# Degree-normalised propagation over the count matrix: node vectors split into two scaled fp16 parts instead of three bf16 parts, with the Vector chain and its link counts reworked

A Trainium2 kernel in raw Bass, reviewed for correctness before it was run.

## The reference

~~~python
import numpy as np
import jax
import jax.numpy as jnp
def _softmax(x, axis=-1):
    return jax.nn.softmax(x, axis=axis)
def _gelu(x):
    return jax.nn.gelu(x, approximate=True)
def _silu(x):
    return jax.nn.silu(x)
def _sigmoid(x):
    return jax.nn.sigmoid(x)
def _layernorm(x, axis=-1, eps=1e-05):
    m = jnp.mean(x, axis=axis, keepdims=True)
    v = jnp.var(x, axis=axis, keepdims=True)
    return (x - m) / jnp.sqrt(v + eps)
def _scatter_add(tgt, idx, src, axis=0):
    return tgt.at[idx].add(src)
def _segment_sum(src, seg, n):
    return jax.ops.segment_sum(src, seg, n)
kernel_name = 'mk_gnn_preln_d2_gnn_r8_6e089a'
def setup_inputs(seed: int=0):
    np.random.seed(seed)
    _w = jnp.asarray
    def _rec_inputs():
        import jax
        import jax.numpy as jnp
        _gk = jax.random.key(seed)
        x = -0.0007083 + 1.001 * jax.random.normal(jax.random.fold_in(_gk, 1), (6250, 48), jnp.float32)
        src = jax.random.randint(jax.random.fold_in(_gk, 2), (200000,), 0, 6250, jnp.int32)
        dst = jax.random.randint(jax.random.fold_in(_gk, 3), (200000,), 0, 6250, jnp.int32)
        _o = jnp.argsort(dst, stable=True)
        src = src[_o]
        dst = dst[_o]
        edge_attr_40 = jax.random.uniform(jax.random.fold_in(_gk, 12), (200000, 40), jnp.float32, 0.0, 1)
        edge_weight = jax.random.uniform(jax.random.fold_in(_gk, 14), (200000,), jnp.float32, 0.0, 6.99999)
        node_type_119 = jax.random.randint(jax.random.fold_in(_gk, 15), (6250,), 0, 119, jnp.int32)
        node_vec = jax.random.uniform(jax.random.fold_in(_gk, 16), (6250,), jnp.float32, 0.0, 1.49999)
        return (x, src, dst, edge_attr_40, edge_weight, node_type_119, node_vec)
    x, src, dst, edge_attr_40, edge_weight, node_type_119, node_vec = _rec_inputs()
    def _L0_gnn_setup():
        import jax, jax.numpy as jnp
        import numpy as np
        CUTOFF = 6.0
        LN_EPS = 1e-05
        key = jax.random.key(seed)
        ks = jax.random.split(key, 16)
        N, E, H, R, NEL, G = (6250, 100000, 48, 40, 119, 32)
        inp = {'h': jax.random.normal(ks[0], (N, H), jnp.float32), 'edge_index': jax.random.randint(ks[1], (2, E), 0, N, jnp.int64), 'edge_attr': jax.random.uniform(ks[2], (E, R), jnp.float32), 'distances': jax.random.uniform(ks[3], (E,), jnp.float32) * 7.0, 'atom_z': jax.random.randint(ks[4], (N,), 0, NEL, jnp.int64), 'node_mult': jax.random.uniform(ks[5], (N,), jnp.float32) + 0.5, 'batch': jnp.zeros((N,), jnp.int64), 'W1': jax.random.normal(ks[6], (H, R), jnp.float32) / np.sqrt(R), 'b1': jax.random.normal(ks[7], (H,), jnp.float32) * 0.01, 'W2': jax.random.normal(ks[8], (H, H), jnp.float32) / np.sqrt(H), 'b2': jax.random.normal(ks[9], (H,), jnp.float32) * 0.01, 'emb': jax.random.normal(ks[10], (NEL, G), jnp.float32) * 0.01, 'adaptW': jax.random.normal(ks[11], (G, G), jnp.float32) * 0.01, 'gamma': jnp.ones((H,), jnp.float32), 'beta': jnp.zeros((H,), jnp.float32)}
        return inp
    _L0_gnn_all = _L0_gnn_setup()
    _L0_gnn_in = {k: v for k, v in _L0_gnn_all.items() if k in ('W1', 'b1', 'W2', 'b2', 'emb', 'adaptW', 'gamma', 'beta')}
    del _L0_gnn_all
    def _L1_gnn_setup():
        import jax, jax.numpy as jnp
        import numpy as np
        N = 12500
        E = 200000
        D = 48
        K = 5
        ALPHA = 0.8
        key = jax.random.key(seed)
        k1, k2 = jax.random.split(key)
        x = jax.random.normal(k1, (N, D), dtype=jnp.float32)
        edge_index = jax.random.randint(k2, (2, E), 0, N, dtype=jnp.int32)
        return {'x': x, 'edge_index': edge_index}
    _L1_gnn_all = _L1_gnn_setup()
    _L1_gnn_in = {k: v for k, v in _L1_gnn_all.items() if k in ()}
    del _L1_gnn_all
    return {'x': x, 'src': src, 'dst': dst, 'edge_attr_40': edge_attr_40, 'edge_weight': edge_weight, 'node_type_119': node_type_119, 'node_vec': node_vec, 'L0_gnn_W1': _L0_gnn_in['W1'], 'L0_gnn_b1': _L0_gnn_in['b1'], 'L0_gnn_W2': _L0_gnn_in['W2'], 'L0_gnn_b2': _L0_gnn_in['b2'], 'L0_gnn_emb': _L0_gnn_in['emb'], 'L0_gnn_adaptW': _L0_gnn_in['adaptW'], 'L0_gnn_gamma': _L0_gnn_in['gamma'], 'L0_gnn_beta': _L0_gnn_in['beta']}
def reference(x, src, dst, edge_attr_40, edge_weight, node_type_119, node_vec, L0_gnn_W1, L0_gnn_b1, L0_gnn_W2, L0_gnn_b2, L0_gnn_emb, L0_gnn_adaptW, L0_gnn_gamma, L0_gnn_beta):
    import jax
    import jax.numpy as jnp
    def _L0_gnn_ref(h, edge_index, edge_attr, distances, atom_z, node_mult, batch, W1, b1, W2, b2, emb, adaptW, gamma, beta):
        import jax, jax.numpy as jnp
        import numpy as np
        CUTOFF = 6.0
        LN_EPS = 1e-05
        src, dst = (edge_index[0], edge_index[1])
        N = h.shape[0]
        gate = jax.nn.silu(edge_attr @ W1.T + b1) @ W2.T + b2
        ei = emb[atom_z[src]]
        ej = emb[atom_z[dst]]
        adapt_logit = jnp.sum(ei * (ej @ adaptW.T), axis=-1, keepdims=True)
        gate = gate + adapt_logit
        cw = jnp.where(distances < CUTOFF, 0.5 * (jnp.cos(jnp.pi * distances / CUTOFF) + 1.0), 0.0)
        mj = node_mult[dst]
        msg = gate * h[dst] * (cw * mj)[:, None]
        agg = jax.ops.segment_sum(msg, src, num_segments=N)
        tot = jax.ops.segment_sum(mj, src, num_segments=N)
        agg = agg / jnp.clip(tot, 1e-08, None)[:, None]
        x = h + agg
        mu = jnp.mean(x, axis=-1, keepdims=True)
        var = jnp.mean(jnp.square(x - mu), axis=-1, keepdims=True)
        return (x - mu) / jnp.sqrt(var + LN_EPS) * gamma + beta
    def _L1_gnn_ref(x, edge_index):
        import jax, jax.numpy as jnp
        import numpy as np
        N = 12500
        E = 200000
        D = 48
        K = 5
        ALPHA = 0.8
        n = x.shape[0]
        loops = jnp.arange(n, dtype=edge_index.dtype)
        row = jnp.concatenate([edge_index[0], loops])
        col = jnp.concatenate([edge_index[1], loops])
        deg = jax.ops.segment_sum(jnp.ones(row.shape, x.dtype), col, num_segments=n)
        dinv = jnp.where(deg > 0, jax.lax.rsqrt(deg), jnp.zeros((), x.dtype))
        w = dinv[row] * dinv[col]
        def step(h, _):
            m = jax.ops.segment_sum(w[:, None] * h[row], col, num_segments=n)
            h = (1.0 - ALPHA) * m + ALPHA * x
            return (h, None)
        h, _ = jax.lax.scan(step, x, None, length=K)
        return h
    edge_index = jnp.stack([src, dst])
    batch0 = jnp.zeros((6250,), jnp.int32)
    h = jnp.maximum(_layernorm(x, axis=-1), 0.0)
    x = x + _L0_gnn_ref(h, edge_index, edge_attr_40, edge_weight, node_type_119, node_vec, batch0, L0_gnn_W1, L0_gnn_b1, L0_gnn_W2, L0_gnn_b2, L0_gnn_emb, L0_gnn_adaptW, L0_gnn_gamma, L0_gnn_beta)
    h = jnp.maximum(_layernorm(x, axis=-1), 0.0)
    x = x + _L1_gnn_ref(h, edge_index)
    return x
_drawn_inputs = setup_inputs
def setup_inputs(seed=0):
    import zlib
    import numpy as np
    out = dict(_drawn_inputs(seed))
    spreads = {'L0_gnn_gamma': (1.0, 0.2), 'L0_gnn_beta': (0.0, 0.1)}
    factors = {'edge_attr_40': 5.164,
     'edge_weight': 4.252,
     'node_vec': 5.912,
     'L0_gnn_b1': 185.517,
     'L0_gnn_b2': 64.0,
     'L0_gnn_emb': 64.0,
     'L0_gnn_adaptW': 64.0}
    for name, (base, spread) in spreads.items():
        noise = np.random.default_rng([zlib.crc32(name.encode()), seed]).standard_normal(out[name].shape)
        drawn = base * np.exp(spread * noise) if base else spread * noise
        out[name] = jnp.asarray(drawn.astype(out[name].dtype))
    for name, factor in factors.items():
        out[name] = (out[name] * factor).astype(out[name].dtype)
    return out
~~~

## The kernel before

This version passed the check below.

Parts that the change does not touch are left out, as marked.

~~~python
from contextlib import ExitStack
import concourse.bass as bass
from concourse import mybir
F32 = mybir.dt.float32
BF16 = mybir.dt.bfloat16
I32 = mybir.dt.int32
I16 = mybir.dt.int16
F16 = mybir.dt.float16
F8 = mybir.dt.float8e4
ALU = mybir.AluOpType
ACT = mybir.ActivationFunctionType
AX = mybir.AxisListType
P = 128
N = 6250
E = 200000
H = 48
R = 40
NEL = 119
G = 32
TE = 125
LO = N // TE
HT = 8
HE = HT * TE
BT = 2 * HT
NB = E // (BT * TE)
T = E // TE
GW = H + 1 + NEL
ACC_ROWS = 6400
NTAB = HT
K = 5
GN = 8
GT = 3
HG = 4
NG = HG * E // HE
QG = 7
FINE = 16
ALPHA = 0.8
CUTOFF = 6.0
LN_EPS = 1e-5
PI = 3.141592653589793
ROUND = 12582912.0
def build(nc, x, src, dst, edge_attr, edge_weight, node_type, node_vec, W1, b1, W2, b2, emb, adaptW,
          gamma, beta, out):
    node_tab = nc.dram_tensor("node_tab", (N, GW), F32).ap()
    node_parts = nc.dram_tensor("node_parts", (N + P, 3 * GW), BF16).ap()
    y_tab = nc.dram_tensor("y_tab", (N, H), F32).ap()
    logit_tab = nc.dram_tensor("logit_tab", (NEL, NEL), F32).ap()
    msg_acc = [nc.dram_tensor(f"msg_acc{i}", (ACC_ROWS, H + 1), F32).ap() for i in range(NTAB)]
    prop_acc = [nc.dram_tensor(f"prop_acc{i}", (ACC_ROWS, H), F32).ap() for i in range(NTAB)]
    src_rows = nc.dram_tensor("src_rows", (T, TE), I16).ap()
    dst_rows = nc.dram_tensor("dst_rows", (T, TE), I16).ap()
    hi_rows = nc.dram_tensor("hi_rows", (T, TE), BF16).ap()
    code_pairs = nc.dram_tensor("code_pairs", (E + GT * P, 2), F32).ap()
    first_edges = nc.dram_tensor("first_edges", (QG * P,), I32).ap()
    counts = nc.dram_tensor("counts", (TE + 1, NG * GN * LO // 2), I16).ap()
    sum_tab = nc.dram_tensor("sum_tab", (N, H + 1), F32).ap()
    with ExitStack() as ctx:
        def sb(name, shape, dt=F32):
            return ctx.enter_context(nc.sbuf_tensor(name, shape, dt))
        def sem(name):
            return ctx.enter_context(nc.semaphore(name))
# ... lines 62 to 92 left out
        stat = sb("stat", [TE, 4, LO])
        dinv = sb("dinv", [TE, LO])
        src_i = sb("src_i", [P, T], I32)
        dst_i = sb("dst_i", [P, T], I32)
# ... lines 97 to 106 left out
        def layer_norm(v, xin, y, sq):
            def bc(a):
                return a.unsqueeze(2).to_broadcast([TE, LO, H])
            link(v.tensor_reduce(stat[:, 0, :], xin, AX.X, ALU.add))
            link(v.tensor_scalar(stat[:, 1, :], stat[:, 0, :], 1.0 / H, None, ALU.mult))
            link(v.tensor_tensor(y, xin, bc(stat[:, 1, :]), ALU.subtract))
            link(v.tensor_tensor(sq, y, y, ALU.mult))
            link(v.tensor_reduce(stat[:, 2, :], sq, AX.X, ALU.add))
# ... lines 115 to 124 left out
        with ExitStack() as setup:
            def ssb(name, shape, dt=F32):
                return setup.enter_context(nc.sbuf_tensor(name, shape, dt))
# ... lines 128 to 155 left out
            ps_row = setup.enter_context(nc.psum_tensor("ps_row", [P, 2, 4, P], F32))
            ps_q = setup.enter_context(nc.psum_tensor("ps_q", [P, 512], F32))
            ps_l = setup.enter_context(nc.psum_tensor("ps_l", [P, 512], F32))
            ps_first = setup.enter_context(nc.psum_tensor("ps_first", [P, 4, 512], F32))
# ... lines 160 to 167 left out
            WEIGHTS = 12
            with nc.allow_non_contiguous_dma(reason="weights of a few KB, transposed once"), nc.Block() as block:
# ... lines 170 to 230 left out
                def _(a):
# ... lines 232 to 254 left out
                    a.activation(near[:, :], wt_c[:, :], ACT.Sin, bias=half_pi[0:TE, :],
                                 scale=-PI / CUTOFF).then_inc(sined, 1)
                    root(a, 1)
                    a.wait_ge(loaded_weights, 16 * WEIGHTS)
# ... lines 259 to 285 left out
                def _(v):
# ... lines 287 to 304 left out
                    link(v.tensor_copy(dst_c[:, :], dst_i[0:TE, :]))
                    link(v.tensor_scalar(near[:, :], src_c[:, :], (TE - 1) / 2, 1.0 / TE, ALU.subtract, ALU.mult))
                    link(v.tensor_scalar(lo_c[:, :], near[:, :], ROUND, ROUND, ALU.add, ALU.subtract))
                    link(v.scalar_tensor_tensor(hi_c[:, :], lo_c[:, :], -float(TE), src_c[:, :], ALU.mult, ALU.add))
                    v.sem_inc(cols_ready, 1)
# ... lines 310 to 322 left out
                    for c in range(QG + 1):
                        link(v.tensor_scalar(below[:, :].rearrange("p (a b) -> p a b", a=4), ps_first[:, :, 0:T // 4],
                                             group_node[:, c:c + 1], 0.0, ALU.is_lt, ALU.add,
                                             accum_out=tiles_below[:, c:c + 1]))
                    link(v.tensor_scalar(tile_at[:, :], tiles_below[:, :], 1.0, 0.0, ALU.subtract, ALU.max))
                    link(v.tensor_copy(tile_at_i[:, :], tile_at[:, :]))
                    v.sem_inc(tile_known, 1)
# ... lines 330 to 333 left out
                    v.tensor_scalar(window_col[:, :], ps_l[:, 128:128 + NB], part_idx[:, :], None, ALU.add)
                    link(v.tensor_tensor(window_f[:, 1, :], window_f[:, 1, :], window_f[:, 0, :], ALU.subtract))
                    link(v.tensor_reduce(window_f[:, 0, 0:1], window_f[:, 1, :], AX.X, ALU.max))
                    link(v.tensor_scalar(flags[0:1, 2:3], window_f[:, 0, 0:1], float(P), None, ALU.is_ge))
# ... lines 338 to 344 left out
                    v.sem_inc(first_known, 1)
                    link(v.tensor_tensor(below[:, 0:QG], first_at[:, 1:QG + 1], first_at[:, 0:QG], ALU.subtract))
                    link(v.tensor_reduce(tiles_below[:, 0:1], below[:, 0:QG], AX.X, ALU.max))
                    link(v.tensor_scalar(flags[:, 1:2], tiles_below[:, 0:1], float(GT * P), None, ALU.is_gt))
# ... lines 349 to 366 left out
        with ExitStack() as splitting:
            part = [splitting.enter_context(nc.sbuf_tensor(f"part{k}", [TE, LO, GW], BF16)) for k in range(3)]
            part_ready, parts_out = sem("part_ready"), sem("parts_out")
            with nc.Block() as block:
# ... lines 371 to 379 left out
                def _(v):
                    for k in range(3):
                        v.tensor_copy(part[k][:, :, :], rows[:, :, :]).then_inc(part_ready, 1)
                        v.wait_ge(part_ready, k + 1)
                        if k < 2:
                            link(v.tensor_tensor(rows[:, :, :], rows[:, :, :], part[k][:, :, :], ALU.subtract))
        def cols(a, h, parts=TE):
            return a[0:parts, bass.ds(h * HT, HT)]
        def bc(a):
            return a.unsqueeze(2).to_broadcast([TE, LO, H])
        def branches(flag_at, usual, other):
            with nc.Block() as block:
# ... lines 392 to 405 left out
        with ExitStack() as nodes:
            tabs = nodes.enter_context(nc.sbuf_tensor("tabs", [TE, 2, LO * (H + 1)], F32))
            summed = nodes.enter_context(nc.sbuf_tensor("summed", [TE, LO * (H + 1)], F32))
            agg = nodes.enter_context(nc.sbuf_tensor("agg", [TE, LO, H + 1], F32))
            work = nodes.enter_context(nc.sbuf_tensor("work", [TE, LO, H], F32))
            sq1 = nodes.enter_context(nc.sbuf_tensor("sq1", [TE, LO, H], F32))
            last_row = nodes.enter_context(nc.sbuf_tensor("last_row", [TE, LO, LO], F8))
            last_row_f = nodes.enter_context(nc.sbuf_tensor("last_row_f", [TE, LO, LO], F32))
            biggest = nodes.enter_context(nc.sbuf_tensor("biggest", [TE, 1], F32))
            ps_flag = nodes.enter_context(nc.psum_tensor("ps_flag", [P, 512], F32))
# ... lines 416 to 418 left out
            with nc.Block() as block:
# ... lines 420 to 444 left out
                def _(v):
# ... lines 446 to 457 left out
                    v.wait_ge(root_done, roots[0])
                    link(v.reciprocal(dinv[:, :], stat[:, 1, :]))
                    for i in range(NTAB):
                        v.wait_ge(tabs_in[i % 2], 16 * (i // 2 + 1))
# ... lines 462 to 482 left out
def layer1_windows(nc, env):
# ... lines 484 to 491 left out
    def sb(name, shape, dt=F32):
        return mine.enter_context(nc.sbuf_tensor(name, shape, dt))
    def psum(name, shape):
        return mine.enter_context(nc.psum_tensor(name, shape, F32))
# ... lines 496 to 517 left out
    hi_iota = sb("hi_iota", [P, TE, HG * GT], BF16)
    code_iota = sb("code_iota", [P, GN * LO], F16)
    hi_hot = sb("hi_hot", [P, 2, TE + 1, HG * GT], BF16)
    code_hot = sb("code_hot", [P, 2, HG * GT, GN * LO], BF16)
# ... lines 522 to 525 left out
    RB = 3
    assert HG == 4
    def ps_bank(k):
        return ps_mlp if k == 2 else ps_count
    loads = [sem("w_loads_even"), sem("w_loads_odd")]
    pairs_in = [sem("w_pairs_in_even"), sem("w_pairs_in_odd")]
# ... lines 532 to 539 left out
    NH = 2 * NB
    ADDS = 16 * HT // 2
    LOADS = 16 * 5
    LINKS = 2
    def sync(sp):
        def load(b, par, first):
# ... lines 546 to 553 left out
            for keys, rows_dram, parts in ((src_keys, src_rows, TE), (hi_keys, hi_rows, TE), (dst_keys, dst_rows, P)):
                sp.dma_start(keys[:, par, :], rows_dram[bass.ds(h * HT, HT), :].rearrange("t e -> (t e)")
                             .partition_broadcast(parts)).then_inc(loads[par], 16)
            at = sp.value_load(window_row[0:1, bass.ds(b, 1)], min_val=0, max_val=N - 1)
            sp.dma_start(window[:, par, :, :].rearrange("p k f -> p (k f)"), node_parts[bass.ds(at, P), :]
                         ).then_inc(loads[par], 16)
            if not first:
                sp.wait_ge(code_ready, h - 1)
                sp.sem_inc(passed, 1)
            for k in range(HG):
                at = sp.value_load(first_row[0:1, bass.ds(h * HG + k, 1)], min_val=0, max_val=E)
                sp.dma_start(pair_in[:, par, k, :, :].rearrange("p i c -> p (i c)"),
                             code_pairs[bass.ds(at, GT * P), :].rearrange("(p i) c -> p (i c)", p=P)
                             ).then_inc(pairs_in[par], 16)
        load(0, 0, True)
# ... lines 569 to 685 left out
    def scalar(a):
# ... lines 687 to 697 left out
        def gates(b, par):
# ... lines 699 to 701 left out
            for i in range(HT):
                m = a.activation(gate[:, par, i, :], ps_gate[0:TE, H * i:H * i + H], ACT.Identity,
                                 bias=adapt_cw[:, par, i:i + 1], scale=cw_c[:, bass.ds(h * HT + i, 1)])
            m.then_inc(gate_sb, 1)
        def combined(b, par):
# ... lines 707 to 749 left out
    def vector(v):
# ... lines 751 to 754 left out
        link(v.tensor_scalar(target[:, :, :].rearrange("p a i -> p (a i)"), zeros[:, 0:2 * HT], trash[:, :], None,
                             ALU.add))
        link(v.tensor_scalar(src_less[:, :], src_c[:, :], trash[0:TE, :], None, ALU.subtract))
        def edge_columns(b, par):
            v.wait_ge(loads[par], LOADS * b + LOADS)
# ... lines 760 to 763 left out
        def half(b, par, first):
            h = 2 * b + par
            n = [0]
            def inner(ins):
                n[0] += 1
                ins.then_inc(dve_half, 1)
                v.wait_ge(dve_half, h * LINKS + n[0])
            if not first:
                v.wait_ge(sum_mm, h - 1)
# ... lines 773 to 783 left out
            v.wait_ge(z_read, h + 1)
            inner(v.scalar_tensor_tensor(firsts[:, par, :], count[:, par, :], 1.0, cols(src_less, h), ALU.is_equal,
                                         ALU.mult))
            if not first:
# ... lines 788 to 792 left out
            for i in range(HT):
                m = v.scalar_tensor_tensor(junk_z[:, i, :], free_idx[0:TE, 0:NEL], ztype[:, par, i:i + 1],
                                           ps_row[0:TE, i // RB, GW * (i % RB) + H + 1:GW * (i % RB + 1)],
                                           ALU.is_equal, ALU.mult, accum_out=adapt[:, par, i:i + 1])
            inner(m)
            v.tensor_tensor(adapt_cw[:, par, :], adapt[:, par, :], cols(cw_c, h), ALU.mult).then_inc(adapt_ready, 1)
            if par == 0 or not isinstance(b, int) or b + 1 < NB:
                edge_columns(b + par, 1 - par)
            v.wait_ge(pairs_in[par], 16 * HG * b + 16 * HG)
            v.tensor_tensor(code_in[:, par, :, :], pair_in[:, par, :, :, 0],
                            group_code[:, bass.ds(h * HG, HG)].unsqueeze(2).to_broadcast([P, HG, GT]), ALU.subtract)
            v.tensor_copy(hi_in[:, par, :, :], pair_in[:, par, :, :, 1]).then_inc(code_ready, 1)
            v.wait_ge(code_ready, h + 1)
# ... lines 806 to 820 left out
            m.then_inc(msg_ready, 1)
            assert n[0] == LINKS
        edge_columns(0, 0)
        half(0, 0, True)
# ... lines 825 to 830 left out
    mine.close()
    return {"sync": sync, "gpsimd": gpsimd, "tensor": tensor, "scalar": scalar, "vector": vector}
def layer1_edges(nc, env):
    sem, link, cols, sp_passed = (env[k] for k in ("sem", "link", "cols", "sp_passed"))
# ... lines 835 to 840 left out
    def sb(name, shape, dt=F32):
        return mine.enter_context(nc.sbuf_tensor(name, shape, dt))
# ... lines 843 to 863 left out
    ps_attr = mine.enter_context(nc.psum_tensor("g_ps_attr", [P, 512], F32))
    ps_hid = mine.enter_context(nc.psum_tensor("g_ps_hid", [P, 512], F32))
    ps_gate = mine.enter_context(nc.psum_tensor("g_ps_gate", [P, 2, 512], F32))
    ps_z = mine.enter_context(nc.psum_tensor("g_ps_z", [P, 2, 512], F32))
    ps_sum = mine.enter_context(nc.psum_tensor("g_ps_sum", [P, 2, 512], F32))
# ... lines 869 to 878 left out
    NH = 2 * NB
    ADDS = 16 * HT // 2
    LINKS = 3
# ... lines 882 to 1011 left out
    def vector(v):
        v.memset(hid[2 * H:2 * H + 1, :, :], 1.0)
        v.memset(sums[:, :, :, :], 0.0)
        link(v.tensor_scalar(target[:, :, :].rearrange("p a i -> p (a i)"), zeros[:, 0:2 * HT], trash[:, :], None, ALU.add))
        link(v.tensor_scalar(src_less[:, :], src_c[:, :], trash[0:TE, :], None, ALU.subtract))
        def half(h, par, first, b):
            n = [0]
            def inner(ins):
                n[0] += 1
                ins.then_inc(dve_half, 1)
                v.wait_ge(dve_half, h * LINKS + n[0])
            v.wait_ge(loads[par], 48 * b + 48)
            if not first:
# ... lines 1025 to 1034 left out
            v.wait_ge(same_ready, h + 1)
            inner(v.scalar_tensor_tensor(firsts[:, par, :], count[:, par, :], 1.0, cols(src_less, h), ALU.is_equal,
                                         ALU.mult))
            if not first:
# ... lines 1039 to 1050 left out
            for i in range(HT):
                m = v.scalar_tensor_tensor(junk_z[:, i, :], free_idx[0:TE, 0:NEL], ztype[:, par, i:i + 1],
                                           gat[0:TE, par, i, H + 1:GW], ALU.is_equal, ALU.mult,
                                           accum_out=adapt[:, par, i:i + 1])
            inner(m)
            v.wait_ge(gate_mm, h + 1)
            for i in range(HT):
# ... lines 1058 to 1061 left out
            v.tensor_copy(msg[:, par, :, H:H + 1], gat[0:TE, par, :, H:H + 1])
            inner(v.tensor_tensor(msg[:, par, :, 0:H], raw[:, :, :],
                                  cols(cw_c, h).unsqueeze(2).to_broadcast([TE, HT, H]), ALU.mult))
            v.sem_inc(msg_ready, 1)
            assert n[0] == LINKS
        half(0, 0, True, 0)
        half(1, 1, True, 0)
# ... lines 1069 to 1071 left out
    mine.close()
    return {"sync": sync, "gpsimd": gpsimd, "tensor": tensor, "scalar": scalar, "vector": vector}
def propagate_edges(nc, env):
    (sem, root, link, bc, cols) = (env[k] for k in ("sem", "root", "link", "bc", "cols"))
    (dst_c, dst_rows, src_i, prop_acc, y_tab, zeros, tri, trash, xn, hn, dinv, stat, out) = (
        env[k] for k in ("dst_c", "dst_rows", "src_i", "prop_acc", "y_tab", "zeros", "tri", "trash", "xn",
                         "hn", "dinv", "stat", "out"))
    NH = 2 * NB
    QT = HT // 4
    mine = ExitStack()
    def sb(name, shape, dt=F32):
        return mine.enter_context(nc.sbuf_tensor(name, shape, dt))
# ... lines 1084 to 1089 left out
    ps_sum = mine.enter_context(nc.psum_tensor("e_ps_sum", [P, 2, 512], F32))
    yn = mine.enter_context(nc.sbuf_tensor("yn_e", [TE, LO, H], F32))
    acc = mine.enter_context(nc.sbuf_tensor("acc_e", [TE, LO, H], F32))
    tabs = mine.enter_context(nc.sbuf_tensor("tabs_e", [TE, 2, LO, H], F32))
# ... lines 1094 to 1098 left out
    tabs_in, tab_read = [sem("p_tabs_even"), sem("p_tabs_odd")], sem("p_tab_read")
    y_ready, y_stored, rezeroed, node_step, first_ready, stored, out_ready = (
        sem("y_ready"), sem("y_stored"), sem("rezeroed"), sem("node_step"), sem("first_ready"), sem("stored"),
        sem("out_ready"))
    NODE = 5
    def sync(sp):
# ... lines 1105 to 1116 left out
        def between(s):
# ... lines 1118 to 1133 left out
            sp.sem_inc(env["sp_passed"], 1)
            sp.dma_start(y_tab.rearrange("(j p) f -> p j f", p=TE), yn[:, :, :]).then_inc(y_stored, 16)
            sp.wait_ge(rezeroed, (s + 1) * (16 * NTAB))
            sp.wait_ge(y_stored, s * 16 + 32)
            sp.sem_inc(env["sp_passed"], 1)
        sp.wait_ge(y_ready, 1)
        sp.dma_start(y_tab.rearrange("(j p) f -> p j f", p=TE), yn[:, :, :]).then_inc(y_stored, 16)
        edges(0)
        between(0)
        with sp.Fori(1, K + 1) as s:
            edges(s)
            between(s)
        sp.wait_ge(out_ready, 1)
        sp.dma_start(out.rearrange("(j p) f -> p j f", p=TE), xn[:, :, :]).then_inc(stored, 16)
        sp.wait_ge(stored, 16)
# ... lines 1149 to 1154 left out
                g = s * NH + h
                if not first:
                    p.wait_ge(sum_mm, g - 1)
                p.sem_inc(pool_passed, 1)
                p.tensor_copy(gat_idx[:, par, :], cols(src_i, h, P)).then_inc(idx_copied, 1)
                p.wait_ge(idx_copied, g + 1)
                p.sem_inc(pool_passed, 1)
                for i in range(HT):
                    p.indirect_dma_start(gat_y[:, par, i, :], None, y_tab,
                                         bass.IndirectOffsetOnAxis(ap=gat_idx[:, par, i:i + 1], axis=0)
                                         ).then_inc(gathered[par][i // QT], 16)
            def scatter(h, par, first):
                g = s * NH + h
                p.wait_ge(sum_sb, g + 2)
                p.wait_ge(target_ready, g + 1)
                for q in range(4):
                    if not first:
                        p.wait_ge(added[q], g * (16 * QT))
                    p.sem_inc(pool_passed, 1)
                    for i in range(QT * q, QT * (q + 1)):
                        p.indirect_dma_start(prop_acc[i], bass.IndirectOffsetOnAxis(ap=target[:, par, i:i + 1], axis=0),
                                             sums_y[:, par, i, :], None, compute_op=ALU.add
                                             ).then_inc(added[q], 16)
            gather(0, 0, True)
            gather(1, 1, True)
            scatter(0, 0, True)
            with p.Fori(1, NB) as b:
                gather(2 * b, 0, False)
                scatter(2 * b - 1, 1, False)
                gather(2 * b + 1, 1, False)
                scatter(2 * b, 0, False)
            scatter(NH - 1, 1, False)
        edges(0)
        with p.Fori(1, K + 1) as s:
            edges(s)
    def tensor(t):
        def edges(s):
            def combine(h, par, b, first):
                g = s * NH + h
                t.wait_ge(same_ready, g + 1)
                for q in range(4):
                    t.wait_ge(gathered[par][q], (s * NB + b + 1) * (16 * QT))
                if not first:
                    t.wait_ge(sum_sb, g)
                for i in range(HT):
                    m = t.matmul(ps_sum[0:TE, par, H * i:H * (i + 1)], same[:, par, i, :], gat_y[0:TE, par, i, :],
                                 start=True, stop=True)
                m.then_inc(sum_mm, 1)
            combine(0, 0, 0, True)
            combine(1, 1, 0, True)
            with t.Fori(1, NB) as b:
                combine(2 * b, 0, b, False)
                combine(2 * b + 1, 1, b, False)
        t.sem_inc(sum_sb, 1)
        edges(0)
        with t.Fori(1, K + 1) as s:
            edges(s)
    def scalar(a):
        def edges(s):
            def back(h, par):
                a.wait_ge(sum_mm, s * NH + h + 1)
                a.wait_ge(target_ready, s * NH + h + 1)
                a.activation(sums_y[0:TE, par, :, :], ps_sum[0:TE, par, 0:HT * H]
                             .rearrange("p (i f) -> p i f", f=H), ACT.Copy).then_inc(sum_sb, 1)
            with a.Fori(0, NB) as b:
                back(2 * b, 0)
                back(2 * b + 1, 1)
        edges(0)
        root(a, 5)
        with a.Fori(1, K + 1) as s:
            edges(s)
    def vector(v):
        def edges(s):
            def half(h, par, first):
                g = s * NH + h
                v.wait_ge(keys[par], (s * NH + (h - par)) * 8 + 16)
                if not first:
                    v.wait_ge(sum_mm, g - 1)
                for i in range(HT):
                    m = v.scalar_tensor_tensor(same[:, par, i, :], key_rows[:, par, TE * i:TE * i + TE],
                                               dst_c[:, bass.ds(h * HT + i, 1)], tri[0:TE, :], ALU.is_equal,
                                               ALU.mult, accum_out=count[:, par, i:i + 1])
                m.then_inc(same_ready, 1)
                v.wait_ge(same_ready, g + 1)
                v.scalar_tensor_tensor(firsts[:, par, :], count[:, par, :], 1.0, cols(dst_less, h), ALU.is_equal,
                                       ALU.mult).then_inc(first_ready, 1)
                v.wait_ge(first_ready, g + 1)
                if not first:
                    for q in range(4):
                        v.wait_ge(added[q], (g - 1) * (16 * QT))
                v.tensor_scalar(target[0:TE, par, :], firsts[:, par, :], trash[0:TE, :], None, ALU.add
                                ).then_inc(target_ready, 1)
            half(0, 0, True)
            half(1, 1, True)
            with v.Fori(1, NB) as b:
                half(2 * b, 0, False)
                half(2 * b + 1, 1, False)
        def collect(s):
            for i in range(NTAB):
                v.wait_ge(tabs_in[i % 2], s * (16 * NTAB // 2) + 16 * (i // 2 + 1))
                if i == 0:
                    m = v.tensor_copy(acc[:, :, :], tabs[:, 0, :, :])
                else:
                    v.wait_ge(tab_read, s * NTAB + i)
                    m = v.tensor_tensor(acc[:, :, :], acc[:, :, :], tabs[:, i % 2, :, :], ALU.add)
                m.then_inc(tab_read, 1)
            v.wait_ge(tab_read, s * NTAB + NTAB)
        v.memset(sums_y[:, :, :, :], 0.0)
        link(v.tensor_scalar(target[:, :, :].rearrange("p a i -> p (a i)"), zeros[:, 0:2 * HT], trash[:, :], None,
                             ALU.add))
        link(v.tensor_scalar(dst_less[:, :], dst_c[:, :], trash[0:TE, :], None, ALU.subtract))
        v.memset(yn[:, :, :], 1.0).then_inc(y_ready, 1)
        edges(0)
        collect(0)
        link(v.tensor_scalar(stat[:, 0, :].unsqueeze(2), acc[:, :, 0:1], 1.0, None, ALU.add))
        v.sem_inc(env["root_asked"], 1)
        v.wait_ge(env["root_done"], 5)
        link(v.reciprocal(dinv[:, :], stat[:, 1, :]))
        v.wait_ge(y_stored, 16)
        v.tensor_tensor(yn[:, :, :], hn[:, :, :], bc(dinv[:, :]), ALU.mult).then_inc(y_ready, 1)
        with v.Fori(1, K + 1) as s:
            edges(s)
            collect(s)
            n = [0]
            def step(ins):
                n[0] += 1
                ins.then_inc(node_step, 1)
                v.wait_ge(node_step, (s - 1) * NODE + n[0])
            step(v.tensor_tensor(acc[:, :, :], acc[:, :, :], yn[:, :, :], ALU.add))
            step(v.tensor_tensor(acc[:, :, :], acc[:, :, :], bc(dinv[:, :]), ALU.mult))
            step(v.tensor_scalar(acc[:, :, :], acc[:, :, :], 1.0 - ALPHA, None, ALU.mult))
            step(v.scalar_tensor_tensor(acc[:, :, :], hn[:, :, :], ALPHA, acc[:, :, :], ALU.mult, ALU.add))
            v.wait_ge(y_stored, s * 16 + 16)
            step(v.tensor_tensor(yn[:, :, :], acc[:, :, :], bc(dinv[:, :]), ALU.mult))
            v.sem_inc(y_ready, 1)
            assert n[0] == NODE
        v.tensor_tensor(xn[:, :, :], xn[:, :, :], acc[:, :, :], ALU.add).then_inc(out_ready, 1)
    mine.close()
    return {"sync": sync, "gpsimd": gpsimd, "tensor": tensor, "scalar": scalar, "vector": vector}
def propagate_counts(nc, env):
    sem, link, bc = env["sem"], env["link"], env["bc"]
    counts, xn, hn, dinv, out = (env[k] for k in ("counts", "xn", "hn", "dinv", "out"))
    mine = ExitStack()
    def sb(name, shape, dt=F32):
        return mine.enter_context(nc.sbuf_tensor(name, shape, dt))
    RING = 5
    PARTS = ((0, 3), (3, 5))
    IT = LO // RING
    CH = TE * LO
    chunk = sb("chunk", [TE, RING, TE, LO], F8)
    y3 = sb("y3", [TE, 2, LO, 3 * H], BF16)
    yn = sb("yn", [TE, LO, H])
    more = sb("more", [TE, LO, H])
    scale = sb("scale", [TE, 2, LO])
    t1, t2 = sb("t1", [TE, 3, H]), sb("t2", [TE, 3, H])
    ps = mine.enter_context(nc.psum_tensor("ps_prop", [P, RING, 512], F32))
    chunk_in = [sem(f"chunk_in{i}") for i in range(RING)]
    chunk_mm, ps_read, y_ready, c_step, out_ready, out_stored = (
        sem("chunk_mm"), sem("ps_read"), sem("c_y_ready"), sem("c_step"), sem("c_out_ready"), sem("c_out_stored"))
    NP = len(PARTS) * IT
    LINKS, LAST_LINKS = 8, 3
    def sync(sp):
        def load(step, it, first):
            for i in range(RING):
                if not first:
                    sp.wait_ge(chunk_mm, (step * IT + it - 1) * RING + i + 1)
                    sp.sem_inc(env["sp_passed"], 1)
                sp.dma_start(chunk[:, i, :, :].rearrange("p m j -> p (m j)").bitcast(I16),
                             counts[0:TE, bass.ds(it * (RING * CH // 2) + i * (CH // 2), CH // 2)]
                             ).then_inc(chunk_in[i], 16)
        load(0, 0, True)
        with sp.Fori(1, IT) as it:
            load(0, it, False)
        with sp.Fori(1, K) as step:
            with sp.Fori(0, IT) as it:
                load(step, it, False)
        sp.wait_ge(out_ready, NP)
        sp.dma_start(out.rearrange("(j p) f -> p j f", p=TE), yn[:, :, :]).then_inc(out_stored, 16)
        sp.wait_ge(out_stored, 16)
    def tensor(t):
        def chunks(step, par, it, first, start):
            n = step * IT + it
            for i in range(RING):
                part = 0 if i < PARTS[0][1] else 1
                t.wait_ge(chunk_in[i], n * 16 + 16)
                if not first:
                    t.wait_ge(ps_read, (n - 1) * 2 + part + 1)
                t.sem_inc(env["pe_passed"], 1)
                for j in range(LO):
                    if start and i == 0 and j % RING in (PARTS[0][0], PARTS[1][0]):
                        t.wait_ge(y_ready, step * NP + j // RING * 2 + (j % RING > 0) + 1)
                        t.sem_inc(env["pe_passed"], 1)
                    m = t.matmul(ps[0:TE, i, 0:3 * H], chunk[:, i, :, j], y3[:, par, j, :], start=(j == 0),
                                 stop=(j == LO - 1))
                m.then_inc(chunk_mm, 1)
        def one_step(step, par, first):
            chunks(step, par, 0, first, True)
            with t.Fori(1, IT) as it:
                chunks(step, par, it, False, False)
        one_step(0, 0, True)
        with t.Fori(0, (K - 1) // 2) as pair:
            one_step(2 * pair + 1, 1, False)
            one_step(2 * pair + 2, 0, False)
    def vector(v):
        def split(par, q, n, link_to):
            at = bass.ds(q, n)
            hi, mid, lo = (y3[:, par, at, H * k:H * k + H] for k in range(3))
            link_to(v.tensor_copy(hi, yn[:, at, :]))
            link_to(v.tensor_tensor(t1[:, 0:n, :], yn[:, at, :], hi, ALU.subtract))
            link_to(v.tensor_copy(mid, t1[:, 0:n, :]))
            link_to(v.tensor_tensor(t2[:, 0:n, :], t1[:, 0:n, :], mid, ALU.subtract))
            return v.tensor_copy(lo, t2[:, 0:n, :])
        def parts(step, par, it, last):
            for part, (a, b) in enumerate(PARTS):
                n, count = b - a, [0]
                number = (step * IT + it) * 2 + part
                q = it * RING + a
                at = bass.ds(q, n)
                def inner(ins):
                    count[0] += 1
                    ins.then_inc(c_step, 1)
                    v.wait_ge(c_step, (K - 1) * NP * LINKS + (it * 2 + part) * LAST_LINKS + count[0] if last
                              else number * LINKS + count[0])
                v.wait_ge(chunk_mm, (step * IT + it) * RING + b)
                inner(v.tensor_tensor(t1[:, 0:n, :], ps[0:TE, a:b, 0:H], yn[:, at, :], ALU.add))
                inner(v.tensor_tensor(t2[:, 0:n, :], ps[0:TE, a:b, H:2 * H], t1[:, 0:n, :], ALU.add))
                v.tensor_tensor(t1[:, 0:n, :], ps[0:TE, a:b, 2 * H:3 * H], t2[:, 0:n, :], ALU.add).then_inc(ps_read, 1)
                v.wait_ge(ps_read, number + 1)
                inner(v.tensor_tensor(t2[:, 0:n, :], t1[:, 0:n, :],
                                      scale[:, int(last), at].unsqueeze(2).to_broadcast([TE, n, H]), ALU.mult))
                if last:
                    v.tensor_tensor(yn[:, at, :], t2[:, 0:n, :], more[:, at, :], ALU.add).then_inc(out_ready, 1)
                    assert count[0] == LAST_LINKS
                else:
                    inner(v.tensor_tensor(yn[:, at, :], t2[:, 0:n, :], more[:, at, :], ALU.add))
                    split(1 - par, q, n, inner).then_inc(y_ready, 1)
                    v.wait_ge(y_ready, (step + 1) * NP + it * 2 + part + 1)
                    assert count[0] == LINKS
        link(v.tensor_tensor(scale[:, 0, :], dinv[:, :], dinv[:, :], ALU.mult))
        link(v.tensor_scalar(scale[:, 0, :], scale[:, 0, :], 1.0 - ALPHA, None, ALU.mult))
        link(v.tensor_scalar(scale[:, 1, :], dinv[:, :], 1.0 - ALPHA, None, ALU.mult))
        link(v.tensor_tensor(yn[:, :, :], hn[:, :, :], bc(dinv[:, :]), ALU.mult))
        for it in range(IT):
            for a, b in PARTS:
                split(0, RING * it + a, b - a, link).then_inc(y_ready, 1)
                v.wait_ge(y_ready, it * 2 + (a > 0) + 1)
        link(v.tensor_scalar(more[:, :, :], yn[:, :, :], ALPHA, None, ALU.mult))
        def one_step(step, par):
            with v.Fori(0, IT) as it:
                parts(step, par, it, False)
        with v.Fori(0, (K - 1) // 2) as pair:
            one_step(2 * pair, 0)
            one_step(2 * pair + 1, 1)
        link(v.scalar_tensor_tensor(more[:, :, :], hn[:, :, :], ALPHA, xn[:, :, :], ALU.mult, ALU.add))
        with v.Fori(0, IT) as it:
            parts(K - 1, 0, it, True)
    def scalar(a):
        pass
    def gpsimd(p):
        pass
    mine.close()
    return {"sync": sync, "gpsimd": gpsimd, "tensor": tensor, "scalar": scalar, "vector": vector}
_INS = ['x', 'src', 'dst', 'edge_attr_40', 'edge_weight', 'node_type_119', 'node_vec', 'L0_gnn_W1', 'L0_gnn_b1',
        'L0_gnn_W2', 'L0_gnn_b2', 'L0_gnn_emb', 'L0_gnn_adaptW', 'L0_gnn_gamma', 'L0_gnn_beta']
_OUTS = [((N, H), 'float32')]
def kernel(**inputs):
    import numpy as _np
    import concourse.bacc as _bacc
    from concourse import mybir as _mybir
    from concourse.bass_utils import run_bass_kernel_spmd as _run
    nc = _bacc.Bacc("TRN2", target_bir_lowering=False, num_devices=1)
    arrays, args = {}, []
    for name in _INS:
        a = _np.ascontiguousarray(inputs[name])
        arrays[f"in_{name}_dram"] = a
        args.append(nc.dram_tensor(f"in_{name}_dram", a.shape, _mybir.dt.from_np(a.dtype), kind="ExternalInput").ap())
    for i, (shape, dtype) in enumerate(_OUTS):
        dt = _mybir.dt.from_np(_np.dtype(dtype))
        args.append(nc.dram_tensor(f"out_{i}_dram", shape, dt, kind="ExternalOutput").ap())
    build(nc, *args)
    r = _run(nc, [arrays], core_ids=[0])
    got = tuple(r.results[0][f"out_{i}_dram"] for i in range(len(_OUTS)))
    return got[0]
~~~

## The change

The count-matrix propagation multiplies fp8 edge counts by a split of the fp32 node vectors. The change replaces three bf16 parts with an fp16 high part and an fp16 residual scaled by 1024, so each matmul streams 96 columns instead of 144 and the Vector engine runs fewer instructions per part. The vectors are carried at 16 times their size to stay clear of small fp16 values. The residual's factor is undone when PSUM is read, and the factor 16 is undone in the last step's scale.

~~~diff
--- before.py
+++ after.py
@@ -1301,9 +1301,10 @@
     PARTS = ((0, 3), (3, 5))
     IT = LO // RING
     CH = TE * LO
     chunk = sb("chunk", [TE, RING, TE, LO], F8)
-    y3 = sb("y3", [TE, 2, LO, 3 * H], BF16)
+    HI, LOW = 16.0, 1024.0
+    y_parts = sb("y_parts", [TE, 2, LO, 2 * H], F16)
     yn = sb("yn", [TE, LO, H])
     more = sb("more", [TE, LO, H])
     scale = sb("scale", [TE, 2, LO])
     t1, t2 = sb("t1", [TE, 3, H]), sb("t2", [TE, 3, H])
@@ -1311,9 +1312,9 @@
     chunk_in = [sem(f"chunk_in{i}") for i in range(RING)]
     chunk_mm, ps_read, y_ready, c_step, out_ready, out_stored = (
         sem("chunk_mm"), sem("ps_read"), sem("c_y_ready"), sem("c_step"), sem("c_out_ready"), sem("c_out_stored"))
     NP = len(PARTS) * IT
-    LINKS, LAST_LINKS = 8, 3
+    LINKS, LAST_LINKS = 5, 2
     def sync(sp):
         def load(step, it, first):
             for i in range(RING):
                 if not first:
@@ -1343,9 +1344,9 @@
                 for j in range(LO):
                     if start and i == 0 and j % RING in (PARTS[0][0], PARTS[1][0]):
                         t.wait_ge(y_ready, step * NP + j // RING * 2 + (j % RING > 0) + 1)
                         t.sem_inc(env["pe_passed"], 1)
-                    m = t.matmul(ps[0:TE, i, 0:3 * H], chunk[:, i, :, j], y3[:, par, j, :], start=(j == 0),
+                    m = t.matmul(ps[0:TE, i, 0:2 * H], chunk[:, i, :, j], y_parts[:, par, j, :], start=(j == 0),
                                  stop=(j == LO - 1))
                 m.then_inc(chunk_mm, 1)
         def one_step(step, par, first):
             chunks(step, par, 0, first, True)
@@ -1357,14 +1358,12 @@
             one_step(2 * pair + 2, 0, False)
     def vector(v):
         def split(par, q, n, link_to):
             at = bass.ds(q, n)
-            hi, mid, lo = (y3[:, par, at, H * k:H * k + H] for k in range(3))
+            hi, lo = (y_parts[:, par, at, H * k:H * k + H] for k in range(2))
             link_to(v.tensor_copy(hi, yn[:, at, :]))
             link_to(v.tensor_tensor(t1[:, 0:n, :], yn[:, at, :], hi, ALU.subtract))
-            link_to(v.tensor_copy(mid, t1[:, 0:n, :]))
-            link_to(v.tensor_tensor(t2[:, 0:n, :], t1[:, 0:n, :], mid, ALU.subtract))
-            return v.tensor_copy(lo, t2[:, 0:n, :])
+            return v.tensor_scalar(lo, t1[:, 0:n, :], LOW, None, ALU.mult)
         def parts(step, par, it, last):
             for part, (a, b) in enumerate(PARTS):
                 n, count = b - a, [0]
                 number = (step * IT + it) * 2 + part
@@ -1376,25 +1375,26 @@
                     v.wait_ge(c_step, (K - 1) * NP * LINKS + (it * 2 + part) * LAST_LINKS + count[0] if last
                               else number * LINKS + count[0])
                 v.wait_ge(chunk_mm, (step * IT + it) * RING + b)
                 inner(v.tensor_tensor(t1[:, 0:n, :], ps[0:TE, a:b, 0:H], yn[:, at, :], ALU.add))
-                inner(v.tensor_tensor(t2[:, 0:n, :], ps[0:TE, a:b, H:2 * H], t1[:, 0:n, :], ALU.add))
-                v.tensor_tensor(t1[:, 0:n, :], ps[0:TE, a:b, 2 * H:3 * H], t2[:, 0:n, :], ALU.add).then_inc(ps_read, 1)
+                v.scalar_tensor_tensor(t2[:, 0:n, :], ps[0:TE, a:b, H:2 * H], 1.0 / LOW, t1[:, 0:n, :], ALU.mult, ALU.add
+                                       ).then_inc(ps_read, 1)
                 v.wait_ge(ps_read, number + 1)
-                inner(v.tensor_tensor(t2[:, 0:n, :], t1[:, 0:n, :],
+                inner(v.tensor_tensor(t1[:, 0:n, :], t2[:, 0:n, :],
                                       scale[:, int(last), at].unsqueeze(2).to_broadcast([TE, n, H]), ALU.mult))
                 if last:
-                    v.tensor_tensor(yn[:, at, :], t2[:, 0:n, :], more[:, at, :], ALU.add).then_inc(out_ready, 1)
+                    v.tensor_tensor(yn[:, at, :], t1[:, 0:n, :], more[:, at, :], ALU.add).then_inc(out_ready, 1)
                     assert count[0] == LAST_LINKS
                 else:
-                    inner(v.tensor_tensor(yn[:, at, :], t2[:, 0:n, :], more[:, at, :], ALU.add))
+                    inner(v.tensor_tensor(yn[:, at, :], t1[:, 0:n, :], more[:, at, :], ALU.add))
                     split(1 - par, q, n, inner).then_inc(y_ready, 1)
                     v.wait_ge(y_ready, (step + 1) * NP + it * 2 + part + 1)
                     assert count[0] == LINKS
         link(v.tensor_tensor(scale[:, 0, :], dinv[:, :], dinv[:, :], ALU.mult))
         link(v.tensor_scalar(scale[:, 0, :], scale[:, 0, :], 1.0 - ALPHA, None, ALU.mult))
-        link(v.tensor_scalar(scale[:, 1, :], dinv[:, :], 1.0 - ALPHA, None, ALU.mult))
+        link(v.tensor_scalar(scale[:, 1, :], dinv[:, :], (1.0 - ALPHA) / HI, None, ALU.mult))
         link(v.tensor_tensor(yn[:, :, :], hn[:, :, :], bc(dinv[:, :]), ALU.mult))
+        link(v.tensor_scalar(yn[:, :, :], yn[:, :, :], HI, None, ALU.mult))
         for it in range(IT):
             for a, b in PARTS:
                 split(0, RING * it + a, b - a, link).then_inc(y_ready, 1)
                 v.wait_ge(y_ready, it * 2 + (a > 0) + 1)
~~~

## The check

The check is the build for the chip, then a run in the instruction-level simulator with its race detector on. The run must end, and the outputs must be finite and agree with the reference within bounds. The ways it can end:

A. it passes
B. a data race: two accesses to the same memory (SBUF, PSUM or DRAM) that nothing orders, a PSUM bank conflict among them
C. a semaphore race: a wait that different increments can meet, or an increment or clear that is not ordered with a wait and can change what the wait sees
D. deadlock or hang: instructions wait on each other for ever, whether the build finds the cycle, the simulator stops, or the run times out
E. NaN or inf turns up in an output or on the way
F. wrong values: finite, but they differ from the reference by more than the check allows
G. a read of memory that was never written or still holds another tile's data, or an access out of bounds
H. the build refuses the kernel: no space, an operand or instruction that the hardware rules do not allow, or a check of the builder such as low-precision accumulation
I. the chip stops the program with an error

## The review, before the run

**Numerics.** ReLU of a 48-wide layer norm is below 7, and `dinv` is at most 1 because of the self loop. So `yn` at scale `HI` stays below about 110, far under the fp16 limit. The rounding residual there is at most 2^-5, which becomes 32 after `LOW`. Two fp16 parts keep about 22 bits.

The scale algebra closes:
- `scale[:, 0]` has no factor of 16, and `more = ALPHA * yn` is taken after the multiply by `HI`, so middle steps stay at scale 16.
- In the last step `(1.0 - ALPHA) / HI` removes the 16, and `more` is rebuilt from unscaled `hn` and `xn`.
- `scalar_tensor_tensor(... 1.0 / LOW, t1, ALU.mult, ALU.add)` computes ps/1024 + t1, as needed.

**Operands and space.** The new instruction has one PSUM input, which the PSUM page allows. `y_parts` takes 19,200 bytes per partition against 28,800. The output of 96 fp32 columns stays in one bank, and every column that is read has been written. fp8 against fp16 operands is a small build risk, since fp8 against bf16 already passed.

**Semaphore counts.**
- A middle part has three `inner` calls in `parts` and two in `split`, so 5 = `LINKS`.
- A last part has two, so 2 = `LAST_LINKS`.
- `c_step` reaches 4·20·5 = 400 before the last loop, which matches `(K - 1) * NP * LINKS`.
- `ps_read` still rises once per part. `y_ready` still rises 20 times per step, and `out_ready` reaches 20.
- The extra `link` for `HI` is straight-line code.

**PE against Vector.** PE rewrites a bank only after `t.wait_ge(ps_read, (n - 1) * 2 + part + 1)`. The increment now sits on the last PSUM reader, the `scalar_tensor_tensor`. `y_parts` keeps its two parities, and PE's old reads are covered by `chunk_mm`. The output DMA waits for all of `out_ready`.

**Scratch tiles `t1` and `t2`, middle steps.** Each instruction is followed by a wait on its own completion. The residual multiply now reads `t1` last, and `v.wait_ge(y_ready, ...)` follows it before the next part overwrites `t1`. The initial splits have the same wait. This is safe.

**Scratch tiles, last step.** This is the place that deserves the least trust. The chain is now:
- `t1 = ps + yn`
- `t2 = ps/LOW + t1`
- `t1 = t2 * scale`
- `yn = t1 + more`, with `.then_inc(out_ready, 1)`

Vector never waits on `out_ready`. The next part waits only on `chunk_mm` and then issues `inner(v.tensor_tensor(t1[:, 0:n, :], ps[...], yn[...]))`, which overwrites `t1`.

`chunk_mm` does not cover the gap. PE's next chunk depends on `ps_read`, which is signalled two Vector instructions before the final add. The last `c_step` wait covers only the scale multiply. So the final add's read of `t1` and the next part's write of `t1` are adjacent on Vector with no completion wait between them. This happens at all 19 boundaries of the last loop.

The old code ended in `t2`. The next part wrote `t1` first, waited on `c_step`, and only then touched `t2`, so the old read had completed.

On silicon a write after a read on one in-order engine is probably harmless. The open question is whether the detector accepts queue order alone. The surrounding code suggests that it does not. `junk_z[:, i, :]` gets a separate slice for each `i` although nobody reads it. The loop that rewrites `below` links every trip. Both look like guards against unsynchronised overlap on one engine. No visible passing code has a write right behind an unwaited read on Vector. The values themselves should be right.

Chances: A 0.41, B 0.50, C 0.01, D 0.02, E 0.01, F 0.02, G 0.01, H 0.02, I 0.00.

Forecast: B.

## The result

The version failed with a data race.

~~~text
RaceCondition: Single-core race (core 0)
WRITE(t1) without proper synchronization with prior op READ(t1) which is DVE instruction #10798, but this WRITE is only synchronized with DVE instructions through #10797.
Prior Instruction I-7479 : DVE TensorTensor out=[dt.float32@yn_set:R[DVE_tmp_7454][[2400, 125], [1, 144]]] in=[dt.float32@t1_set:[[144, 125], [1, 144]], dt.float32@more_set:R[DVE_tmp_7480][[2400, 125], [1, 144]]] op=AluOpType.add  update:S[c_out_ready]++1
Current Instruction I-7485 : DVE TensorTensor out=[dt.float32@t1_set:[[144, 125], [1, 96]]] in=[dt.float32@ps_prop_set+1536:[[2560, 125], [512, 2], [1, 48]], dt.float32@yn_set:R[DVE_tmp_7492][[2400, 125], [1, 96]]] op=AluOpType.add  update:S[c_step]++1
~~~

## The repair

A later version passed the same check. Against the failing version:

~~~diff
--- before.py
+++ after.py
@@ -1377,18 +1377,19 @@
                 v.wait_ge(chunk_mm, (step * IT + it) * RING + b)
                 inner(v.tensor_tensor(t1[:, 0:n, :], ps[0:TE, a:b, 0:H], yn[:, at, :], ALU.add))
                 v.scalar_tensor_tensor(t2[:, 0:n, :], ps[0:TE, a:b, H:2 * H], 1.0 / LOW, t1[:, 0:n, :], ALU.mult, ALU.add
                                        ).then_inc(ps_read, 1)
                 v.wait_ge(ps_read, number + 1)
                 inner(v.tensor_tensor(t1[:, 0:n, :], t2[:, 0:n, :],
                                       scale[:, int(last), at].unsqueeze(2).to_broadcast([TE, n, H]), ALU.mult))
                 if last:
                     v.tensor_tensor(yn[:, at, :], t1[:, 0:n, :], more[:, at, :], ALU.add).then_inc(out_ready, 1)
+                    v.wait_ge(out_ready, it * 2 + part + 1)
                     assert count[0] == LAST_LINKS
                 else:
                     inner(v.tensor_tensor(yn[:, at, :], t1[:, 0:n, :], more[:, at, :], ALU.add))
                     split(1 - par, q, n, inner).then_inc(y_ready, 1)
                     v.wait_ge(y_ready, (step + 1) * NP + it * 2 + part + 1)
                     assert count[0] == LINKS
         link(v.tensor_tensor(scale[:, 0, :], dinv[:, :], dinv[:, :], ALU.mult))
         link(v.tensor_scalar(scale[:, 0, :], scale[:, 0, :], 1.0 - ALPHA, None, ALU.mult))
         link(v.tensor_scalar(scale[:, 1, :], dinv[:, :], (1.0 - ALPHA) / HI, None, ALU.mult))
~~~

## Why

The fault is a write after a read on the scratch tile `t1`, in the last propagation step, with both instructions on the Vector engine.

In the failing version the last branch of `parts` runs this chain:

1. `t1 = ps + yn`, through `inner`, so it is waited on through `c_step`.
2. `t2 = ps / LOW + t1`, waited on through `ps_read`.
3. `t1 = t2 * scale`, through `inner`, waited on through `c_step`.
4. `v.tensor_tensor(yn[:, at, :], t1[:, 0:n, :], more[:, at, :], ALU.add).then_inc(out_ready, 1)`. It reads `t1`, and Vector never waits for it.

The next part first waits on `chunk_mm`, then overwrites `t1` with instruction 1.

The tool text shows this pair. The prior instruction reads `t1` as `[1, 144]`, which is n = 3 and so part 0, and updates `c_out_ready`. The current one writes `t1` as `[1, 96]`, which is n = 2 and so part 1. It reads `ps_prop_set+1536`, which is 3 · 512, so `a` = 3. The pair therefore lies inside one trip, from part 0 to part 1. "Only synchronized with DVE instructions through #10797" fits the `c_step` wait on the scale multiply, directly before the unwaited add #10798.

The `chunk_mm` wait cannot close the gap. For banks 3 and 4, `part` is 1, and PE waits for `ps_read` of (n − 1)·2 + 2 = 2n. That value is reached when the previous trip's part 1 has been read. Nothing in that chain needs the current trip's part 0, still less its final add.

The earlier version ended in `t2`. Its next part wrote `t1` first and waited for that write before touching `t2`, so the old read was covered. Removing one add from the chain made `t1` both the last tile read and the first written. The middle steps were safe because they end in `v.wait_ge(y_ready, ...)`.

The repair adds one line, `v.wait_ge(out_ready, it * 2 + part + 1)`. `out_ready` rises once per part of the last step and nothing else raises it, so the value names exactly the add just issued: 1 in the first part and 20 = `NP` in the last. The next part cannot issue before the read of `t1` has completed. This adds the missing order, so by the detector's rule it is a cure. There are 19 boundaries: 10 inside trips and 9 between them. The wait after the twentieth add protects no later write of `t1`.

The fp16 parts, `HI`, `LOW`, the 96-column matmuls and `LINKS, LAST_LINKS = 5, 2` are not wrong in themselves, though the two-part split is what shortened the chain. They stand unchanged in the version that passed, which also settles the numerics and the counts within the check's bounds.

The report does not name the loop trip. Ending the chain in `t2` again, by letting the scale multiply of the last step write `t2`, would be another possible repair (not run).

## On a chip

No harm on a chip is shown. Between two Vector instructions, the Vector engine page measures stale data for a read right after a write, while this is a write right after a read on one in-order queue. The page describes a pipeline flush between instructions, but it also says that an instruction which is not held starts earlier, and by its model nothing holds the second add here, since all the operands start in one quadrant. Damage may still be unlikely, but no page or run shown measures this case.

## The review in hindsight

The review named the fault, and its letter was right. The deciding step was following the scratch tiles over the part boundary in the last branch: "Vector never waits on `out_ready`", and the next part "overwrites `t1`". Comparing with the old chain, which "ended in `t2`", explained why the earlier version had passed.

It was unsure whether the detector takes queue order as enough, and left 0.41 on a pass. It used evidence from the code for this: the separate `junk_z[:, i, :]` slices, and the linked trips over `below`. The run confirms that the detector did not take queue order as enough here; it does not show why those slices and links were written.

One argument was weaker than it could have been. The review said that PE's next chunk depends on `ps_read`, "signalled two Vector instructions before the final add". At the reported boundary, the `ps_read` value that banks 3 and 4 need is reached in the previous trip, so `chunk_mm` gives no order with part 0 of the current trip at all. The conclusion stands either way.

## What to carry to other kernels

When a chain that alternates between two scratch tiles gains or loses a step, check again which tile the last instruction reads and which the next trip writes first. Check each branch's ending separately: here the middle steps ended in a completion wait and the last step did not. The race detector did not accept order on one engine's queue for a write after a read. A wait on the reader's own completion semaphore made the version pass.
